# A change to a kernel

A Trainium2 kernel in Tile. Each change is traced through the code before it is run; then its result is given, and at the end why.

## The inputs

From the reference program:

~~~python
kernel_name = 'mk_sandwich_d1_jaxref_r2_b403cd'
_drawn_inputs = setup_inputs
def setup_inputs(seed: int=0):
    np.random.seed(seed)
    _w = jnp.asarray
    def _L0_attn_setup():
        import jax, jax.numpy as jnp
        import numpy as np
        H = 16
        W = 64
        NEG = -1000000000.0
        def _neighborhood(t, nb):
            tp = jnp.pad(t, ((0, 0), (W, W), (0, 0), (0, 0)))
            idx = jnp.arange(nb)[:, None] * W + jnp.arange(3 * W)[None, :]
            return tp[:, idx]
        key = jax.random.key(seed)
        k0, k1, k2 = jax.random.split(key, 3)
        B, N, C = (2, 2048, 512)
        x = jax.random.normal(k0, (B, N, C), dtype=jnp.float32)
        w_qkv = jax.random.normal(k1, (C, 3 * C), dtype=jnp.float32) * 0.02
        w_out = jax.random.normal(k2, (C, C), dtype=jnp.float32) * 0.02
        b_out = jnp.zeros((C,), dtype=jnp.float32)
        return {'x': x, 'w_qkv': w_qkv, 'w_out': w_out, 'b_out': b_out}
    _L0_attn_in = _L0_attn_setup()
    def _L0_ffn_setup():
        import jax, jax.numpy as jnp
        import numpy as np
        B, N, D = (4, 1024, 512)
        SPARSITY = 0.01
        key = jax.random.key(seed)
        k1, k2, k3 = jax.random.split(key, 3)
        x = jax.random.normal(k1, (B, N, D), dtype=jnp.float32)
        spatial = jax.random.normal(k2, (D, D), dtype=jnp.float32) * 0.02
        freq = jnp.fft.fft(spatial, axis=-1)
        k = int(D * SPARSITY)
        mag = jnp.abs(freq)
        kth = jax.lax.top_k(mag, k)[0][:, -1:]
        w_sparse = jnp.where(mag >= kth, freq, 0.0 + 0j)
        bias = jax.random.normal(k3, (D,), dtype=jnp.float32) * 0.01
        return {'x': x, 'w_freq_real': jnp.real(w_sparse).astype(jnp.float32), 'w_freq_imag': jnp.imag(w_sparse).astype(jnp.float32), 'bias': bias}
    _L0_ffn_in = _L0_ffn_setup()
    _d = {'L0_attn_x': _L0_attn_in['x'], 'L0_attn_w_qkv': _L0_attn_in['w_qkv'], 'L0_attn_w_out': _L0_attn_in['w_out'], 'L0_attn_b_out': _L0_attn_in['b_out'], 'L0_ffn_w_freq_real': _L0_ffn_in['w_freq_real'], 'L0_ffn_w_freq_imag': _L0_ffn_in['w_freq_imag'], 'L0_ffn_bias': _L0_ffn_in['bias']}
    _x0 = _d['L0_attn_x']
    _d['L0_attn_x'] = jax.random.normal(jax.random.fold_in(jax.random.key(seed), 1), (2, 8192, 512), dtype=_x0.dtype)
    del _x0
    return _d
def setup_inputs(seed=0):
    import zlib
    import numpy as np
    out = dict(_drawn_inputs(seed))
    spreads = {'L0_attn_b_out': (0.0, 0.1)}
    factors = {'L0_ffn_bias': 8.0}
    for name, (base, spread) in spreads.items():
        noise = np.random.default_rng([zlib.crc32(name.encode()), seed]).standard_normal(out[name].shape)
        drawn = base * np.exp(spread * noise) if base else spread * noise
        out[name] = jnp.asarray(drawn.astype(out[name].dtype))
    for name, factor in factors.items():
        out[name] = (out[name] * factor).astype(out[name].dtype)
    return out
~~~

## The kernel

This version passes the check below.

~~~python
import math
from collections import defaultdict
from contextlib import ExitStack
import numpy as np
import concourse.bass as bass
import concourse.tile as tile
from concourse import mybir
from concourse.masks import make_identity
from concourse._compat import with_exitstack
F32 = mybir.dt.float32
F32R = mybir.dt.float32r
AF = mybir.ActivationFunctionType
ALU = mybir.AluOpType
AX = mybir.AxisListType
P = 128
H = 16
W = 64
HALF = W // 2
EPS = 1e-5
MASKED = -1e30
LOWEST = -3e38
TB = 512
NB = TB // P
WIN = P + W
@with_exitstack
def kernel_body(
    ctx: ExitStack,
    tc: tile.TileContext,
    x: bass.AP,
    w_qkv: bass.AP,
    w_out: bass.AP,
    b_out: bass.AP,
    f_bias: bass.AP,
    xt: bass.AP,
    quads: bass.AP,
    edge_rows: bass.AP,
    edge_cols: bass.AP,
    dft: bass.AP,
    masks: bass.AP,
    fold: bass.AP,
    out: bass.AP,
):
    nc = tc.nc
    B, N, C = x.shape
    DH = C // H
    KC = C // P
    R = P // DH
    NCHUNK = N // TB
    NG = N // W
    SCALE = DH**-0.5
    K0 = NG
    BACK = P - HALF
    KW = NG + BACK + TB + HALF
    const = ctx.enter_context(tc.tile_pool(name="const", bufs=1))
    dram = ctx.enter_context(tc.tile_pool(name="dram", bufs=1, space=bass.MemoryType.DRAM))
    ident = const.tile([P, P], F32, name="ident")
    make_identity(nc, ident)
    identr = const.tile([P, P], F32R, name="identr")
    nc.vector.tensor_copy(identr, ident)
    neghalf = const.tile([P, NB], F32, name="neghalf")
    nc.gpsimd.memset(neghalf, -0.5)
    qkd = [[dram.tile([4, P, N], F32, name=f"qkd_{b}_{c}") for c in range(KC)] for b in range(B)]
    kgd = [dram.tile([KC, 2, P, NG], F32, name=f"kgd_{b}") for b in range(B)]
    vd = [dram.tile([N, C], F32, name=f"vd_{b}") for b in range(B)]
    attd = [dram.tile([KC, 2, P, N], F32, name=f"attd_{b}") for b in range(B)]
    wfd = dram.tile([C, C], F32, name="wfd")
    def passes(ps, pairs):
        terms = []
        for (wh, wl), (mh, ml) in pairs:
            terms += [(wh, mh), (wh, ml), (wl, mh)]
        for i, (w, m) in enumerate(terms):
            nc.tensor.matmul(ps, w, m, start=(i == 0), stop=(i == len(terms) - 1))
    def mean_rstd(pool, mv, n, name):
        r = pool.tile([P, NB], F32, tag="rstd", name=f"rstd_{name}", bufs=6)
        nc.gpsimd.tensor_scalar_add(r[:, :n], mv[:, :, 1], EPS)
        nc.gpsimd.tensor_tensor(r[:, :n], r[:, :n], neghalf[:, :n], ALU.pow)
        return r
    def stats(pool, mv, src, name):
        bs = pool.tile([P, 6], F32, tag="bs", name=f"bs_{name}", bufs=4)
        nc.vector.bn_stats(bs, src)
        nc.vector.bn_aggr(mv, bs)
    order = [(b, n) for b in range(B) for n in range(NCHUNK)]
    NK = len(order)
    units = [(b, n, c) for b, n in order for c in range(KC)]
    NU = len(units)
    ctx.enter_context(tc.manual_schedule())
    early = ctx.enter_context(ExitStack())
    early_ps = ctx.enter_context(ExitStack())
    ps_s = early_ps.enter_context(tc.tile_pool(name="ps_s", bufs=3, space=bass.MemoryType.PSUM))
    ks, qbufs, zd = [], [], []
    fixed, QS, MX = {}, {}, {}
    def inside(u):
        return 0 <= u < NU
    def heads(ap):
        return ap.rearrange("(r d) t -> d r t", d=DH)
    def key_query_tiles(pool, which):
        if "fold" not in fixed:
            fixed["fold"] = pool.tile([P, KW], F32, name="fold_f")
            nc.sync.dma_start(out=fixed["fold"][96:P, :], in_=fold)
        t = fixed["fold"]
        for c in which:
            k = pool.tile([P, R, KW], F32R, name=f"ks_{c}")
            q = pool.tile([P, R, TB], F32R, name=f"qs_{c}")
            nc.gpsimd.memset(q[96:P].bitcast(F32), 0.0)
            nc.vector.tensor_copy(k[96:P], t[96:P, :].unsqueeze(1).to_broadcast([P - 96, R, KW]))
            ks.append(k)
            qbufs.append(q)
    def early_tiles(kp):
        mask = fixed["mask"] = kp.tile([P, 3, WIN], F32, name="mask")
        nc.sync.dma_start(out=mask, in_=masks.rearrange("v q k -> q v k"))
        key_query_tiles(kp, (0, 1))
        zd.append(dram.tile([4, R, TB], F32, name="zd"))
        nc.sync.dma_start(out=zd[0], in_=qbufs[0][96 : 96 + 4].bitcast(F32))
    def load_unit(u, g):
        if not inside(u):
            return
        b, n, c = units[u]
        qs = QS[u] = qbufs[u % len(qbufs)]
        lo, hi = n * TB - BACK, (n + 1) * TB + HALF
        a, z = max(lo, 0), min(hi, N)
        if g == 0:
            nc.sync.dma_start(out=qs[96 : 96 + 4].bitcast(F32), in_=zd[0])
            if a > lo:
                nc.gpsimd.memset(ks[c][0:96, :, K0 : K0 + a - lo].bitcast(F32), 0.0)
            if z < hi:
                nc.gpsimd.memset(ks[c][0:96, :, K0 + z - lo : KW].bitcast(F32), 0.0)
        q, k = [(0, 2), (0, 3), (1, 2)][g]
        rows = slice(g * DH, (g + 1) * DH)
        nc.sync.dma_start(out=qs[rows].bitcast(F32), in_=heads(qkd[b][c][q, :, n * TB : (n + 1) * TB]))
        nc.sync.dma_start(
            out=ks[c][rows, :, K0 + a - lo : K0 + z - lo].bitcast(F32), in_=heads(qkd[b][c][k, :, a:z])
        )
        if n == 0:
            nc.sync.dma_start(out=ks[c][rows, :, 0:NG].bitcast(F32), in_=heads(kgd[b][c, k - 2]))
    def scores(u, i):
        b, n, c = units[u]
        j, r = divmod(i, R)
        if i == 0:
            MX[u] = fixed["wk"].tile([P, NB, 2, R], F32, tag="mx", name=f"mx_{u}", bufs=3)
        mx = MX[u]
        ps = ps_s.tile([P, NB, P], F32, tag="s", name=f"s_{u}_{i}").rearrange("p j q -> p (j q)")
        ps = ps[:, 0 : 2 * WIN].rearrange("p (i w) -> p i w", i=2)
        k = ks[c][:, r, :]
        both = bass.AP(tensor=k.tensor, offset=k.offset, ap=[k.ap[0], [K0 + W + j * P, 2], [1, WIN]])
        nc.tensor.matmul(ps, QS[u][:, r, j * P : (j + 1) * P], both, start=True, stop=True)
        nc.vector.tensor_reduce(mx[:, j, 0, r : r + 1], ps[:, 0, 0:NG], AX.X, ALU.max)
        variant = 0 if n == 0 and j == 0 else 2 if n == NCHUNK - 1 and j == NB - 1 else 1
        junk = fixed["wk"].tile([P, WIN], F32, tag="junk", name=f"junk_{u}_{i}")
        nc.vector.tensor_tensor_reduce(
            junk, ps[:, 1, :], fixed["mask"][:, variant, :], 1.0, LOWEST, ALU.add, ALU.max, mx[:, j, 1, r : r + 1]
        )
    def negate(u):
        mx = MX.pop(u)
        mm = fixed["wk"].tile([P, NB, 2, 2 * R], F32R, tag="mm", name=f"mm_{u}")
        flat = mx.rearrange("p j g r -> p j (g r)")
        nc.vector.tensor_scalar_mul(mm[:, :, 0], flat, -1.0)
        nc.vector.scalar_tensor_tensor(mm[:, :, 1], flat, -1.0, mm[:, :, 0], ALU.mult, ALU.subtract)
        MX[u] = mm
    def maxima(u):
        mm = MX.pop(u)
        pool, tag = (ps_s, "s") if u == 0 else (fixed["ps_n"], "n")
        pm = pool.tile([P, NB, P], F32, tag=tag, name=f"pm_{u}")[0 : 4 * R]
        for j in range(NB):
            nc.tensor.matmul(pm[:, j], mm[:, j].rearrange("p i k -> p (i k)"), identr, start=True, stop=True)
        mr = fixed["wk"].tile([4 * R, TB], F32R, tag="mr", name=f"mr_{u}", bufs=1)
        nc.scalar.copy(mr, pm.rearrange("k j q -> k (j q)"))
        MX[u] = mr
    def store_maxima(u):
        md = dram.tile([4 * R, TB], F32, tag="md", name=f"md_{u}", bufs=3)
        nc.sync.dma_start(out=md, in_=MX.pop(u).bitcast(F32))
        MX[u] = md
    def fold_maxima(u):
        nc.sync.dma_start(
            out=QS[u][96 : 96 + 4].bitcast(F32), in_=MX.pop(u).rearrange("(k r) t -> k r t", r=R)
        )
    with ExitStack() as cx:
        wp = cx.enter_context(tc.tile_pool(name="wp", bufs=1))
        ld = cx.enter_context(tc.tile_pool(name="ld", bufs=2))
        ps_t = cx.enter_context(tc.tile_pool(name="ps_t", bufs=1, space=bass.MemoryType.PSUM))
        ps_m = cx.enter_context(tc.tile_pool(name="ps_m", bufs=4, space=bass.MemoryType.PSUM))
        wh = wp.tile([P, KC, 3 * C], F32R, name="wh")
        wl = wp.tile([P, KC, 3 * C], F32R, name="wl")
        xs, raw, spread, xT, kgs = {}, {}, {}, {}, {}
        def load_x(k):
            if k < NK:
                b, n = order[k]
                xs[k] = ld.tile([P, NB, C], F32, tag="x", name=f"x_{k}", bufs=1)
                nc.sync.dma_start(
                    out=xs[k], in_=x[b, n * TB : (n + 1) * TB, :].rearrange("(j p) c -> p j c", p=P)
                )
        def load_xt(k):
            if k < NK:
                b, n = order[k]
                raw[k] = ld.tile([P, KC, TB], F32, tag="xt", name=f"xt_{k}")
                nc.sync.dma_start(
                    out=raw[k], in_=xt[b, :, n * TB : (n + 1) * TB].rearrange("(k p) t -> p k t", p=P)
                )
        def moments(k):
            st = {}
            def measure(j):
                if j == 0:
                    st["mv"] = ld.tile([P, NB, 2], F32, tag="mv", name=f"mv_{k}")
                stats(ld, st["mv"][:, j], xs[k][:, j], f"x{k}_{j}")
            def finish():
                load_x(k + 1)
                both = st["both"] = ld.tile([P, 2, NB], F32, tag="both", name=f"both_{k}")
                nc.gpsimd.tensor_copy(both[:, 0], st["mv"][:, :, 0])
                nc.gpsimd.tensor_scalar_add(both[:, 1], st["mv"][:, :, 1], EPS)
                nc.gpsimd.tensor_tensor(both[:, 1], both[:, 1], neghalf, ALU.pow)
            def turn():
                pt = ps_t.tile([P, P], F32, tag="t", name=f"pt_{k}")[0 : 2 * NB]
                nc.tensor.transpose(pt, st["both"].rearrange("p i j -> p (i j)"), ident)
                row = ld.tile([2 * NB, P], F32, tag="row", name=f"row_{k}")
                nc.scalar.copy(row, pt)
                rowd = st["rowd"] = dram.tile([2, TB], F32, tag="rowd", name=f"rowd_{k}", bufs=2)
                nc.sync.dma_start(out=rowd.rearrange("i (j t) -> (i j) t", t=P), in_=row)
            def fetch():
                spread[k] = ld.tile([P, 2, TB], F32, tag="spread", name=f"spread_{k}")
                nc.sync.dma_start(out=spread[k], in_=st["rowd"].partition_broadcast(P))
            return [lambda j=j: measure(j) for j in range(NB)] + [finish, turn, fetch]
        def normalize(k, kc):
            t, (mean, r) = raw[k][:, kc], (spread[k][:, i] for i in range(2))
            nc.vector.tensor_tensor(t, t, mean, ALU.subtract)
            nc.gpsimd.tensor_tensor(t, t, r, ALU.mult)
        def split_tokens(k, kc):
            if kc == 0:
                xT[k] = [ld.tile([P, KC, TB], F32R, tag=f"xT{i}", name=f"xT{i}_{k}") for i in range(2)]
            t = raw[k][:, kc]
            hi, lo = (a[:, kc] for a in xT[k])
            nc.scalar.copy(hi, t)
            nc.vector.tensor_tensor(lo, t, hi, ALU.subtract)
            if kc == KC - 1:
                load_xt(k + 2)
        second = moments(1)
        with tc.tile_pool(name="setup", bufs=1, side="right") as sp:
            HC = C // 2
            KH = HC // P
            def load(src, name):
                t = sp.tile(list(src.shape), F32, name=name)
                nc.sync.dma_start(out=t, in_=src)
                return t
            def halves(ap):
                return ap.rearrange("(t p) o -> p t o", p=P)
            def split(src, name):
                hi = sp.tile(list(src.shape), F32R, name=f"{name}_h")
                lo = sp.tile(list(src.shape), F32R, name=f"{name}_l")
                nc.scalar.copy(hi, src)
                nc.vector.tensor_tensor(lo, src, hi, ALU.subtract)
                return hi, lo
            def folded(which, ops):
                q = [load(halves(quads[which, i]), f"quad_{which}_{i}") for i in (0, 3, 1, 2)]
                first, s, d = ops
                nc.vector.tensor_tensor(q[0], q[0], q[1], first)
                nc.vector.tensor_tensor(q[2], q[2], q[3], first)
                nc.vector.tensor_tensor(q[1], q[s[0]], q[s[1]], s[2])
                nc.vector.tensor_tensor(q[3], q[d[0]], q[d[1]], d[2])
                return q[1], q[3]
            er = load(edge_rows.rearrange("(a i) o -> a i o", a=1), "er")
            ec = load(halves(edge_cols), "ec")
            a_cos, b_sin = folded(0, (ALU.add, (0, 2, ALU.add), (0, 2, ALU.subtract)))
            cos = load(halves(dft[0]), "dft_0")
            a_cos, cos = split(a_cos, "ac"), split(cos, "cos")
            a_sin, b_cos = folded(1, (ALU.subtract, (0, 2, ALU.add), (2, 0, ALU.subtract)))
            nc.vector.tensor_tensor(a_sin[0:1, 0], er[:, 0], er[:, 1], ALU.add)
            nc.vector.tensor_tensor(b_cos[:, :, 0], ec[:, :, 0], ec[:, :, 1], ALU.add)
            nc.vector.tensor_tensor(b_sin[:, :, 0], ec[:, :, 2], ec[:, :, 3], ALU.subtract)
            nc.vector.tensor_tensor(b_sin[0:1, 0], er[:, 3], er[:, 2], ALU.subtract)
            sin = load(halves(dft[1]), "dft_1")
            load_x(0)
            a_sin, sin, b_cos, b_sin = (
                split(t, name) for t, name in ((a_sin, "as"), (sin, "sin"), (b_cos, "bc"), (b_sin, "bs"))
            )
            def product(ps, terms, cols):
                passes(
                    ps,
                    [
                        ((a[0][:, k, cols], a[1][:, k, cols]), (f[0][:, k], f[1][:, k]))
                        for a, f in terms
                        for k in range(KH)
                    ],
                )
            pieces = {}
            def load_weights(i, c):
                cols = slice(i * C + c * P, i * C + (c + 1) * P)
                t = pieces[i, c] = sp.tile([P, KC, P], F32, tag="raw", name=f"w_{i}_{c}", bufs=4)
                nc.sync.dma_start(out=t, in_=w_qkv[:, cols].rearrange("(k p) o -> p k o", p=P))
            def split_weights(i, c):
                t = pieces[i, c]
                cols = slice(i * C + c * P, i * C + (c + 1) * P)
                nc.scalar.copy(wh[:, :, cols], t)
                nc.vector.tensor_tensor(wl[:, :, cols], t, wh[:, :, cols], ALU.subtract)
            parts = [(i, c) for c in range(KC) for i in range(2)] + [(2, c) for c in range(KC)]
            for i, p in enumerate(parts[:4]):
                load_weights(*p)
                if i == 1:
                    load_xt(0)
            def weights(i):
                split_weights(*parts[i])
                if i + 4 < len(parts):
                    load_weights(*parts[i + 4])
            first = moments(0)
            todo = [
                [lambda: weights(0), lambda: weights(1)],
                first[5:] + [lambda: load_xt(1)],
                [lambda: weights(2), lambda: weights(3)],
                [lambda: normalize(0, 0), lambda: normalize(0, 1), lambda: weights(4)],
                [lambda: split_tokens(0, 0), lambda: normalize(0, 2), lambda: split_tokens(0, 1), lambda: normalize(0, 3)],
                [lambda: split_tokens(0, 2), lambda: split_tokens(0, 3), lambda: weights(5), *second[:2]],
                [*second[2:5], lambda: weights(6), lambda: weights(7)],
                [lambda i=i: weights(i) for i in range(8, 12)],
            ]
            for step in first[:5]:
                step()
            sums = [sp.tile([P, KH, C], F32R, name=f"sum_{i}") for i in range(4)]
            for c in range(KH):
                cols = slice(c * P, (c + 1) * P)
                for i, terms in enumerate(([(a_cos, cos), (a_sin, sin)], [(b_cos, cos), (b_sin, sin)])):
                    pa = ps_m.tile([P, C], F32, tag="mm", name=f"pa_{c}_{i}")
                    product(pa, terms, cols)
                    hi, lo = sums[2 * i][:, c], sums[2 * i + 1][:, c]
                    nc.scalar.copy(hi, pa)
                    nc.vector.tensor_tensor(lo, pa, hi, ALU.subtract)
                    for step in todo.pop(0):
                        step()
            for d in range(KC):
                cols = slice(d * P, (d + 1) * P)
                pm = ps_m.tile([P, C], F32, tag="mm", name=f"pm_{d}")
                product(pm, [(sums[0:2], cos), (sums[2:4], sin)], cols)
                m = sp.tile([P, C], F32, tag="m", name=f"m_{d}", bufs=2)
                nc.scalar.mul(m, pm, 1.0 / C)
                nc.sync.dma_start(out=wfd[d * P : (d + 1) * P, :], in_=m)
                for step in todo.pop(0):
                    step()
        kpe = early.enter_context(tc.tile_pool(name="kpe", bufs=1, side="right"))
        fixed["wk"] = early.enter_context(tc.tile_pool(name="wke", bufs=2, side="right"))
        wk = cx.enter_context(tc.tile_pool(name="wk", bufs=2, side="right"))
        def project(k, c, st, is_k):
            b, n = order[k]
            hi, lo = xT[k]
            pp = ps_m.tile([P, TB], F32, tag="mm", name=f"pp_{k}_{c}_{is_k}")
            cols = slice(is_k * C + c * P, is_k * C + (c + 1) * P)
            passes(pp, [((wh[:, kc, cols], wl[:, kc, cols]), (hi[:, kc], lo[:, kc])) for kc in range(KC)])
            nc.scalar.copy(st[:, 2 * is_k], pp)
            nc.vector.tensor_tensor(st[:, 2 * is_k + 1], pp, st[:, 2 * is_k], ALU.subtract)
            if is_k:
                G = TB // W
                nc.gpsimd.tensor_copy(kgs[b][:, c, :, n * G : (n + 1) * G], st[:, 2:4, ::W])
                nc.sync.dma_start(
                    out=qkd[b][c][:, :, n * TB : (n + 1) * TB].rearrange("i p t -> p i t"),
                    in_=st.bitcast(F32),
                )
                if n == NCHUNK - 1:
                    nc.sync.dma_start(
                        out=kgd[b][c].rearrange("i p g -> p i g"), in_=kgs[b][:, c].bitcast(F32)
                    )
        def values(k, j):
            b, n = order[k]
            hi, lo = xT[k]
            toks = slice(j * P, (j + 1) * P)
            pv = ps_m.tile([P, C], F32, tag="mm", name=f"pv_{k}_{j}")
            passes(
                pv,
                [((hi[:, kc, toks], lo[:, kc, toks]), (wh[:, kc, 2 * C :], wl[:, kc, 2 * C :])) for kc in range(KC)],
            )
            v = wk.tile([P, C], F32, tag="v", name=f"v_{k}_{j}", bufs=4)
            if j % 2:
                nc.vector.tensor_copy(v, pv)
            else:
                nc.scalar.copy(v, pv)
            nc.sync.dma_start(out=vd[b][n * TB + j * P : n * TB + (j + 1) * P, :], in_=v)
        def beside(k):
            parts = [[] for _ in range(12)]
            if k == 0:
                for i in range(2):
                    parts[1 + i].append(second[5 + i])
            if k + 2 < NK:
                m = moments(k + 2)
                for i, at in enumerate((0, 0, 1, 1, 2, 4, 6)):
                    parts[at].append(m[i])
            if k + 1 < NK:
                for kc in range(KC):
                    parts[3 + 2 * kc].append(lambda kc=kc: normalize(k + 1, kc))
                    parts[5 + 2 * kc].append(lambda kc=kc: split_tokens(k + 1, kc))
            if k == NK - 2:
                parts[0].append(lambda: early_tiles(kpe))
                for u in range(2):
                    for g in range(3):
                        parts[5 + 3 * u + g].append(lambda u=u, g=g: load_unit(u, g))
            if k == NK - 1:
                steps = [lambda i=i: scores(0, i) for i in range(R * NB)] + [lambda: negate(0)]
                steps += [lambda i=i: scores(1, i) for i in range(3)] + [lambda: maxima(0), lambda: store_maxima(0)]
                steps += [lambda i=i: scores(1, i) for i in range(3, 11)] + [lambda: fold_maxima(0)]
                steps += [lambda i=i: scores(1, i) for i in range(11, R * NB)] + [lambda: negate(1)]
                for i, step in enumerate(steps):
                    parts[i * 12 // len(steps)].append(step)
            return parts
        for k, (b, n) in enumerate(order):
            if n == 0:
                kgs[b] = wk.tile([P, KC, 2, NG], F32R, tag="kgs", name=f"kgs_{b}")
            parts = beside(k)
            def aside():
                for step in parts.pop(0):
                    step()
            for c in range(KC):
                st = wk.tile([P, 4, TB], F32R, tag="qk", name=f"qk_{k}_{c}")
                for i in range(2):
                    aside()
                    project(k, c, st, i)
            for j in range(NB):
                aside()
                values(k, j)
    tail = ctx.enter_context(ExitStack())
    with ExitStack() as cx:
        keep = tail.enter_context(tc.tile_pool(name="keep", bufs=1))
        kp = cx.enter_context(tc.tile_pool(name="kp", bufs=1))
        wk = cx.enter_context(tc.tile_pool(name="wk2", bufs=4))
        wv = cx.enter_context(tc.tile_pool(name="wv", bufs=2))
        ps_p = cx.enter_context(tc.tile_pool(name="ps_p", bufs=2, space=bass.MemoryType.PSUM))
        ps_n = fixed["ps_n"] = cx.enter_context(tc.tile_pool(name="ps_n", bufs=2, space=bass.MemoryType.PSUM))
        ps_d = cx.enter_context(tc.tile_pool(name="ps_d", bufs=1, space=bass.MemoryType.PSUM))
        PT, VT, NUM, DEN, VG, RB = {}, {}, {}, {}, {}, {}
        key_query_tiles(kp, (2, 3))
        for g in range(3):
            load_unit(2, g)
        ones = keep.tile([P, 8, DH], F32, name="ones")
        nc.gpsimd.memset(ones, 0.0)
        for j in range(8):
            nc.gpsimd.memset(ones[:, j, j : j + 1], 1.0)
        def load_near(b, n):
            vh = wv.tile([P, C], F32, tag="vh", name=f"vh_{b}_{n}")
            if n == 0:
                nc.gpsimd.memset(vh[0:BACK], 0.0)
                nc.sync.dma_start(out=vh[BACK:P], in_=vd[b][0:HALF, :])
                VG[b] = wv.tile([NG, C], F32, tag="vg", name=f"vg_{b}")
                nc.sync.dma_start(out=VG[b], in_=vd[b].rearrange("(g w) c -> g w c", w=W)[:, 0, :])
            else:
                nc.sync.dma_start(out=vh, in_=vd[b][n * TB - BACK : n * TB + HALF, :])
            vt = wv.tile([P, NB, C], F32, tag="vt", name=f"vt_{b}_{n}")
            VT[b, n] = (vt, vh)
        def load_values(b, n, m):
            vt = VT[b, n][0]
            t0 = n * TB + HALF + m * P
            whole = min(2, (N - t0) // P)
            nc.sync.dma_start(
                out=vt[:, m : m + whole],
                in_=vd[b][t0 : t0 + whole * P, :].rearrange("(m p) c -> p m c", p=P),
            )
            if whole < 2:
                nc.gpsimd.memset(vt[P - HALF :, m + whole], 0.0)
                nc.sync.dma_start(out=vt[0 : P - HALF, m + whole], in_=vd[b][t0 + whole * P :, :])
        class Softmax:
            def __init__(self, u):
                self.u = u
                self.b, self.n, self.c = units[u]
                self.g, self.l = [None, None], [None, None]
                PT[u] = self
            def exp(self, dst, src):
                nc.scalar.activation(dst, src, AF.Exp, scale=SCALE)
            def product(self, ps, r, lo, m, q0, w):
                nc.tensor.matmul(
                    ps, ks[self.c][:, r, lo : lo + m], QS[self.u][:, r, q0 : q0 + w], start=True, stop=True
                )
            def local(self, ps, r, m, q0, w):
                self.product(ps, r, K0 + (m + 1) * P, P, q0, w)
            def glob(self, r):
                pair, i = divmod(r, 2)
                if i == 0:
                    self.g[pair] = wk.tile([NG, 2, TB], F32, tag="ptg", name=f"ptg_{self.u}_{pair}", bufs=4)
                ps = ps_p.tile([P, TB], F32, tag="p", name=f"pg_{self.u}_{r}")
                self.product(ps[0:NG], r, 0, NG, 0, TB)
                self.exp(self.g[pair][:, i], ps[0:NG])
            def first(self, r):
                pair, i = divmod(r, 2)
                if i == 0:
                    self.l[pair] = wk.tile([P, 2, 4 * WIN], F32, tag="ptl", name=f"ptl_{self.u}_{pair}", bufs=4)
                l = self.l[pair][:, i]
                ps = ps_p.tile([P, TB], F32, tag="p", name=f"pa_{self.u}_{r}")
                self.local(ps[:, 0:WIN], r, 0, 0, WIN)
                self.local(ps[:, WIN : 2 * WIN], r, 1, P, WIN)
                self.local(ps[:, 2 * WIN :], r, 3, 3 * P, P)
                self.exp(l[:, W : W + 2 * WIN], ps[:, 0 : 2 * WIN])
                self.exp(l[:, W + 3 * WIN :], ps[:, 2 * WIN :])
            def second(self, pair):
                pl = self.l[pair]
                ps = ps_p.tile([P, TB], F32, tag="p", name=f"pb_{self.u}_{pair}")
                for i in range(2):
                    self.local(ps[:, i * WIN : (i + 1) * WIN], 2 * pair + i, 2, 2 * P, WIN)
                for i in range(2):
                    self.local(ps[:, 2 * WIN + i * W : 2 * WIN + (i + 1) * W], 2 * pair + i, -1, 0, W)
                self.exp(
                    pl[:, :, W + 2 * WIN : W + 3 * WIN], ps[:, 0 : 2 * WIN].rearrange("p (i w) -> p i w", i=2)
                )
                self.exp(pl[:, :, 0:W], ps[:, 2 * WIN :].rearrange("p (i w) -> p i w", i=2))
            def select(self, pair):
                pl = self.l[pair].rearrange("p i w -> p (i w)")
                def part(at, w):
                    return bass.AP(tensor=pl.tensor, offset=pl.offset + at, ap=[pl.ap[0], [WIN, 8], [1, w]])
                def keep(at, w, step, base):
                    nc.gpsimd.affine_select(
                        part(at, w), part(at, w), [[0, 8], [step, w]], ALU.is_ge, 0.0, base=base, channel_multiplier=-step
                    )
                keep(W, P, 1, -1)
                keep(P, W, -1, 0)
                keep(0, W, -1, -W)
                if self.n == 0:
                    nc.gpsimd.memset(self.l[pair][0:BACK, :, 0:W], 0.0)
                if self.n == NCHUNK - 1:
                    nc.gpsimd.memset(self.l[pair][P - HALF :, :, W + 3 * WIN :], 0.0)
            def add(self, ps, fn, start):
                for r in range(R):
                    at, lhsT, rhs = fn(r)
                    dst = ps[r * DH : (r + 1) * DH, at]
                    if len(rhs.shape) == 3:
                        dst = dst.rearrange("p (m w) -> p m w", w=P)[:, :, 0 : rhs.shape[2]]
                    nc.tensor.matmul(dst, lhsT, rhs, start=start, stop=True, skip_group_check=True)
            def head(self, r):
                return slice((self.c * R + r) * DH, (self.c * R + r + 1) * DH)
            def num_g(self):
                NUM[self.u] = keep.tile([P, 2, TB], F32, tag="num", name=f"num_{self.u}", bufs=8)
                ps = ps_n.tile([P, TB], F32, tag="n", name=f"ng_{self.u}")
                vg = VG[self.b]
                self.add(ps, lambda r: (slice(0, TB), vg[:, self.head(r)], self.g[r // 2][:, r % 2]), True)
                nc.scalar.copy(NUM[self.u][:, 0], ps)
            def den_g(self):
                if self.c == 0:
                    DEN[self.b, self.n] = ps_d.tile([P, TB], F32, tag="d", name=f"den_{self.b}_{self.n}")
                self.add(
                    DEN[self.b, self.n],
                    lambda r: (slice(0, TB), ones[0:NG, 2 * self.c], self.g[r // 2][:, r % 2]),
                    self.c == 0,
                )
            def num_l(self, m):
                if m < 0:
                    self.nl = ps_n.tile([P, TB], F32, tag="n", name=f"nl_{self.u}")
                vt, vh = VT[self.b, self.n]
                v = vh if m < 0 else vt[:, m]
                at, src = max(m, 0) * P, W + m * WIN
                w = W if m < 0 else P if m == NB - 1 else WIN
                src = 0 if m < 0 else src
                self.add(
                    self.nl,
                    lambda r: (slice(at, at + w), v[:, self.head(r)], self.l[r // 2][:, r % 2, src : src + w]),
                    m < 0,
                )
                if m == NB - 1:
                    nc.scalar.copy(NUM[self.u][:, 1], self.nl)
            def den_l(self, late):
                first, w = (0, W) if late else (W, P)
                def of(r):
                    l = self.l[r // 2][:, r % 2]
                    return (
                        slice(0, TB),
                        ones[:, 2 * self.c + 1],
                        bass.AP(tensor=l.tensor, offset=l.offset + first, ap=[l.ap[0], [WIN, NB], [1, w]]),
                    )
                self.add(DEN[self.b, self.n], of, False)
        def den_copy(b, n):
            ds = keep.tile([P, TB], F32, tag="ds", name=f"ds_{b}_{n}", bufs=1)
            nc.scalar.copy(ds, DEN.pop((b, n)))
            RB[b, n] = ds
        def den_store(b, n):
            ds = RB[b, n]
            dd = RB[b, n] = dram.tile([R * 8, TB], F32, tag="dd", name=f"dd_{b}_{n}", bufs=2)
            for r in range(R):
                nc.sync.dma_start(out=dd[r * 8 : (r + 1) * 8, :], in_=ds[r * DH : r * DH + 8, :])
        def den_load(b, n):
            dd = RB[b, n]
            dc = RB[b, n] = keep.tile([P, R * 8 * TB // P], F32, tag="dc", name=f"dc_{b}_{n}", bufs=1)
            nc.sync.dma_start(out=dc, in_=dd.rearrange("k (a t) -> (k a) t", t=dc.shape[1]))
        def den_invert(b, n):
            dc = RB[b, n]
            rc = RB[b, n] = keep.tile(list(dc.shape), F32, tag="rc", name=f"rc_{b}_{n}", bufs=1)
            nc.vector.reciprocal(rc, dc)
        def rec_store(b, n):
            rc = RB[b, n]
            rd = dram.tile([R * 8, TB], F32, tag="rd", name=f"rd_{b}_{n}", bufs=2)
            nc.sync.dma_start(out=rd.rearrange("k (a t) -> (k a) t", t=rc.shape[1]), in_=rc)
            rb = keep.tile([P, 8, TB], F32, tag="rb", name=f"rb_{b}_{n}", bufs=1)
            RB[b, n] = (rd, rb)
        def rec_spread(b, n, r):
            rd, rb = RB[b, n]
            nc.sync.dma_start(
                out=rb[r * DH : (r + 1) * DH], in_=rd[r * 8 : (r + 1) * 8, :].partition_broadcast(DH)
            )
        def combine(u, g):
            b, n, c = units[u]
            num, rb = NUM[u], RB[b, n][1]
            eng = nc.vector if g else nc.gpsimd
            eng.tensor_tensor(num[:, g], num[:, g], rb[:, 2 * c + g], ALU.mult)
            if g == 1:
                nc.gpsimd.tensor_tensor(num[:, 1], num[:, 0], num[:, 1], ALU.add)
        def split(u, part):
            hi, lo = (NUM[u][:, i].bitcast(F32R) for i in range(2))
            if part == 0:
                nc.scalar.copy(hi, NUM[u][:, 1])
            else:
                nc.vector.tensor_tensor(lo, NUM[u][:, 1], hi, ALU.subtract)
        def store(u):
            b, n, c = units[u]
            nc.sync.dma_start(
                out=attd[b][c, :, :, n * TB : (n + 1) * TB].rearrange("i p t -> p i t"), in_=NUM.pop(u)
            )
        PLAN = """
            S S g0 ng
            S S mx a0 dg
            S S g1 a1 n- n0
            S S b0 n1
            S S g2 a2 n2
            S S g3 n3 dl
            S S a3 b1
            S S de
        """
        FIRST = """
            g0
            a0 g1
            mx a1 b0
            S S g2
            S S S S a2
            S S S S g3
            S S S S a3
            S S b1
        """
        FINAL = [(0, combine, 0), (1, combine, 1), (4, split, 0), (6, split, 1), (7, store)]
        FIRST_AT = 3
        plan, at_first = ([line.split() for line in p.strip().splitlines()] for p in (PLAN, FIRST))
        later = defaultdict(list)
        load_near(*units[0][0:2])
        for m in (0, 2):
            load_values(*units[0][0:2], m)
        for s in range(NU + 1):
            ops = {}
            if inside(s + 2):
                it = iter(range(R * NB))
                ops["S"] = lambda: scores(s + 2, next(it))
            if inside(s + 1):
                ops["mx"] = lambda: maxima(s + 1)
            if inside(s):
                e = Softmax(s)
                for r in range(R):
                    ops[f"g{r}"] = lambda r=r: e.glob(r)
                    ops[f"a{r}"] = lambda r=r: e.first(r)
                for pair in range(R // 2):
                    ops[f"b{pair}"] = lambda pair=pair: (e.second(pair), e.select(pair))
            if inside(s - 1):
                v = PT.pop(s - 1)
                ops |= {"ng": v.num_g, "dg": v.den_g, "n-": lambda: v.num_l(-1)}
                for m in range(NB):
                    ops[f"n{m}"] = lambda m=m: v.num_l(m)
                ops |= {"dl": lambda: v.den_l(True), "de": lambda: v.den_l(False)}
            also = later.pop(s, []) if s < NU - 1 else []
            also += [(g, lambda g=g: load_unit(s + 3, g)) for g in range(3)]
            if inside(s + 1):
                also += [(2, lambda: store_maxima(s + 1)), (4, lambda: fold_maxima(s + 1))]
                b, n, c = units[s + 1]
                if c == 0:
                    also.append((3, lambda b=b, n=n: load_near(b, n)))
                    also += [(5 + m, lambda b=b, n=n, m=m: load_values(b, n, m)) for m in (0, 2)]
            for i, line in enumerate(plan if s else at_first):
                for op in line:
                    if op in ops:
                        ops[op]()
                for at, fn, *_ in also:
                    if at == i:
                        fn()
            if inside(s + 2):
                negate(s + 2)
            if inside(s - 1) and units[s - 1][2] == KC - 1:
                b, n, c = units[s - 1]
                for slot, at, fn, *args in (
                    (1, 0, den_copy),
                    (1, 1, den_store),
                    (1, 4, den_load),
                    (1, 7, den_invert),
                    (2, 1, rec_store),
                    (2, 4, rec_spread, 0),
                    (2, 5, rec_spread, 1),
                    (2, 6, rec_spread, 2),
                    (2, 7, rec_spread, 3),
                ):
                    if s == NU and fn is den_copy:
                        den_copy(b, n)
                    else:
                        later[s + slot].append((at, lambda fn=fn, args=(b, n, *args): fn(*args)))
                for i in range(KC):
                    for at, fn, *args in FINAL:
                        slot, at = divmod(FIRST_AT * (i == 0) + at, len(plan))
                        u = s - KC + i
                        step = (at, lambda fn=fn, u=u, args=args: fn(u, *args), fn is combine and s < NU)
                        later[s + 3 + i + slot].append(step)
        rest = []
        for s in sorted(later):
            for _, fn, *now in sorted(later[s], key=lambda e: e[0]):
                if now == [True]:
                    fn()
                else:
                    rest.append(fn)
    early_ps.close()
    early.close()
    with ExitStack() as cx:
        kp = cx.enter_context(tc.tile_pool(name="kp3", bufs=1, side="right"))
        la = cx.enter_context(tc.tile_pool(name="la3", bufs=3))
        ld = cx.enter_context(tc.tile_pool(name="ld3", bufs=3))
        wk = cx.enter_context(tc.tile_pool(name="wk3", bufs=2))
        ps_o = cx.enter_context(tc.tile_pool(name="ps_o", bufs=3, space=bass.MemoryType.PSUM))
        ps_t = cx.enter_context(tc.tile_pool(name="ps_t3", bufs=2, space=bass.MemoryType.PSUM))
        ps_f = cx.enter_context(tc.tile_pool(name="ps_f", bufs=3, space=bass.MemoryType.PSUM))
        ah, xs = {}, {}
        def load_att(k):
            if k < NK:
                assert k < NK - 1 or not rest
                b, n = order[k]
                ah[k] = la.tile([P, KC, 2, TB], F32R, tag="att", name=f"att_{k}")
                nc.sync.dma_start(
                    out=ah[k].rearrange("p c i t -> p (c i) t").bitcast(F32),
                    in_=attd[b][:, :, :, n * TB : (n + 1) * TB].rearrange("c i p t -> p (c i) t"),
                )
        def load_x3(k):
            if k < len(order):
                b, n = order[k]
                xs[k] = ld.tile([P, NB, C], F32, tag="x", name=f"x3_{k}")
                nc.sync.dma_start(
                    out=xs[k], in_=x[b, n * TB : (n + 1) * TB, :].rearrange("(j p) c -> p j c", p=P)
                )
        def weights(src, name):
            t = kp.tile([P, KC, C], F32, name=f"{name}_f")
            nc.sync.dma_start(out=t, in_=src.rearrange("(k p) c -> p k c", p=P))
            hi = kp.tile([P, KC, C], F32R, name=f"{name}_h")
            lo = kp.tile([P, KC, C], F32R, name=f"{name}_l")
            def split():
                nc.scalar.copy(hi, t)
                nc.vector.tensor_tensor(lo, t, hi, ALU.subtract)
            return hi, lo, split
        wo = weights(w_out, "wo")
        load_att(0)
        wf = weights(wfd, "wf")
        bo = kp.tile([P, C], F32, name="bo")
        bf = kp.tile([P, C], F32, name="bf")
        nc.sync.dma_start(out=bo, in_=b_out.partition_broadcast(P))
        nc.sync.dma_start(out=bf, in_=f_bias.partition_broadcast(P))
        load_att(1)
        for k in range(3):
            load_x3(k)
        class Block:
            def __init__(self, k, j):
                self.k, self.j, self.name = k, j, f"{k}_{j}"
            def small(self, what, shape):
                return wk.tile([P, *shape], F32, tag=what[:2], name=f"{what}_{self.name}", bufs=8)
            def moments(self, src, which):
                mv = self.small(f"mv{which}", [1, 2])
                stats(wk, mv[:, 0, :], src, f"{which}{self.name}")
                return mv[:, 0, 0:1], mean_rstd(wk, mv, 1, f"{which}{self.name}")[:, 0:1]
            def shift(self, mean, r, which):
                sh = self.small(f"sh{which}", [1])
                nc.gpsimd.tensor_scalar(sh, mean, r, -1.0, ALU.mult, ALU.mult)
                return sh
            def project(self):
                att = ah[self.k]
                toks = slice(self.j * P, (self.j + 1) * P)
                self.po = ps_o.tile([P, C], F32, tag="o", name=f"po_{self.name}")
                passes(
                    self.po, [((att[:, c, 0, toks], att[:, c, 1, toks]), (wo[0][:, c], wo[1][:, c])) for c in range(KC)]
                )
            def aside(self):
                if self.j == 0:
                    load_att(self.k + 2)
                if self.k > 0 and rest:
                    rest.pop(0)()
            def first(self):
                self.t = wk.tile([P, C], F32, tag="t", name=f"t_{self.name}", bufs=3)
                nc.vector.tensor_tensor(self.t, self.po, bo, ALU.add)
                self.m1, self.r1 = self.moments(self.t, "a")
                self.s1 = self.shift(self.m1, self.r1, "a")
            def residual(self):
                self.x1 = xs[self.k][:, self.j, :]
                nc.vector.scalar_tensor_tensor(self.x1, self.t, self.r1, self.x1, ALU.mult, ALU.add)
                self.m2, self.r2 = self.moments(self.x1, "b")
                self.s2 = self.shift(self.m2, self.r2, "b")
            def normalize(self):
                self.xn = wk.tile([P, C], F32, tag="xn", name=f"xn3_{self.name}", bufs=3)
                nc.scalar.activation(self.xn, self.x1, AF.Identity, bias=self.s2, scale=self.r2)
            def transpose(self):
                pt = ps_t.tile([P, KC, P], F32, tag="t", name=f"pt3_{self.name}")
                for kc in range(KC):
                    nc.tensor.transpose(pt[:, kc, :], self.xn[:, kc * P : (kc + 1) * P], ident)
                hi = wk.tile([P, KC, P], F32R, tag="xh", name=f"xh_{self.name}")
                lo = wk.tile([P, KC, P], F32R, tag="xl", name=f"xl_{self.name}")
                nc.scalar.copy(hi, pt)
                nc.vector.tensor_tensor(lo, pt, hi, ALU.subtract)
                self.xT = (hi, lo)
            def ffn(self):
                hi, lo = self.xT
                self.pf = ps_f.tile([P, C], F32, tag="f", name=f"pf_{self.name}")
                passes(self.pf, [((hi[:, c], lo[:, c]), (wf[0][:, c], wf[1][:, c])) for c in range(KC)])
            def last(self):
                self.t2 = wk.tile([P, C], F32, tag="t2", name=f"t2_{self.name}", bufs=3)
                nc.vector.tensor_tensor(self.t2, self.pf, bf, ALU.add)
                m3, self.r3 = self.moments(self.t2, "c")
                s3 = self.shift(m3, self.r3, "c")
                self.s3 = self.small("sumc", [1])
                nc.gpsimd.tensor_tensor(self.s3, s3, self.s1, ALU.add)
            def finish(self):
                b, n = order[self.k]
                nc.scalar.activation(self.t2, self.t2, AF.Identity, bias=self.s3, scale=self.r3)
                nc.gpsimd.tensor_tensor(self.x1, self.x1, self.t2, ALU.add)
                if self.j == NB - 1:
                    nc.sync.dma_start(
                        out=out[b, n * TB : (n + 1) * TB, :].rearrange("(j p) c -> p j c", p=P),
                        in_=xs.pop(self.k),
                    )
                    load_x3(self.k + 3)
        blocks = [Block(k, j) for k in range(len(order)) for j in range(NB)]
        def of(i):
            return blocks[i] if 0 <= i < len(blocks) else None
        wo[2]()
        wf[2]()
        load_att(2)
        for i in range(len(blocks) + 6):
            for back, steps in (
                (3, ("transpose",)),
                (0, ("aside",)),
                (2, ("normalize",)),
                (5, ("finish",)),
                (0, ("project",)),
                (1, ("residual",)),
                (4, ("last",)),
                (3, ("ffn",)),
                (0, ("first",)),
            ):
                blk = of(i - back)
                for step in steps if blk else ():
                    getattr(blk, step)()
_INS = [
    "L0_attn_x",
    "L0_attn_w_qkv",
    "L0_attn_w_out",
    "L0_attn_b_out",
    "L0_ffn_bias",
]
def _folds(re, im):
    n = re.shape[0]
    h = n // 2
    to = slice(n - 1, h, -1)
    quads = np.zeros((2, 4, h, h), re.dtype)
    rows = np.zeros((4, h), re.dtype)
    cols = np.zeros((h, 4), re.dtype)
    for i, w in enumerate((re, im)):
        quads[i, 0] = w[:h, :h]
        quads[i, 1, :, 1:] = w[:h, to]
        quads[i, 2, 1:, :] = w[to, :h]
        quads[i, 3, 1:, 1:] = w[to, to]
        rows[2 * i] = w[h, :h]
        rows[2 * i + 1, 1:] = w[h, to]
        cols[:, 2 * i] = w[:h, h]
        cols[1:, 2 * i + 1] = w[to, h]
    rows[2, 0] = 0
    rows[3, 0] = re[h, h]
    return quads, rows, cols
def _dft(n):
    turn = np.outer(np.arange(n // 2 + 1), np.arange(n)) % n * (2.0 * math.pi / n)
    cos, sin = np.cos(turn), np.sin(turn)
    sin[0] = cos[-1]
    return np.stack([cos[:-1], sin[:-1]]).astype(np.float32)
def _masks():
    q = np.arange(P)[:, None]
    k = np.arange(WIN)[None, :]
    inside = (k >= q) & (k < q + W)
    seen = np.stack([inside & (k >= HALF), inside, inside & (k < P + HALF)])
    return np.where(seen, 0.0, MASKED).astype(np.float32)
def _fold(ng):
    f = np.zeros((P - 96, ng + P + TB), np.float32)
    f[0:4:2, :ng] = 1.0
    f[1:4:2, ng:] = 1.0
    return f
def kernel(**inputs):
    import concourse.bacc as bacc
    from concourse.bass_utils import run_bass_kernel_spmd
    nc = bacc.Bacc("TRN2", target_bir_lowering=False, num_devices=1)
    given = {name: np.ascontiguousarray(inputs[name]) for name in _INS}
    _, N, C = given["L0_attn_x"].shape
    given["xt"] = np.ascontiguousarray(given["L0_attn_x"].transpose(0, 2, 1))
    folds = _folds(np.asarray(inputs["L0_ffn_w_freq_real"]), np.asarray(inputs["L0_ffn_w_freq_imag"]))
    given |= dict(zip(("quads", "rows", "cols"), folds))
    given |= {"dft": _dft(C), "masks": _masks(), "fold": _fold(N // W)}
    arrays, args = {}, []
    for name, a in given.items():
        arrays[f"in_{name}_dram"] = a
        args.append(
            nc.dram_tensor(f"in_{name}_dram", a.shape, mybir.dt.from_np(a.dtype), kind="ExternalInput").ap()
        )
    shape = given["L0_attn_x"].shape
    args.append(nc.dram_tensor("out_0_dram", shape, F32, kind="ExternalOutput").ap())
    with tile.TileContext(nc) as tc:
        kernel_body(tc, *args)
    r = run_bass_kernel_spmd(nc, [arrays], core_ids=[0])
    return r.results[0]["out_0_dram"]
~~~

## The check

Each version is built for the chip and then run in the instruction-level simulator with its race detector on. The run must end, and the outputs must be finite and agree with the reference within bounds. A version can fail by a data race, a semaphore race, a deadlock, NaN or inf, wrong values, a read of memory that it has not written, or a refusal by the build. The simulator fills memory that was never written with NaN and refuses most reads of bytes that still belong to an earlier tile. Tile gives a tile its slot at its first write; tiles of one tag take their slots in the order in which the code first writes them, while other ready work may be reordered; a deadlock over slots is found when the kernel is built. The race detector takes semaphore waits and drains, with what follows from them, as order. Queue order serves between TensorE's matmuls and transposes, except in the row-tile case below; on another engine it does not order a compute instruction's write after an earlier compute instruction's read, whatever the distance. It also counts as data races, when nothing orders them, two engines on one PSUM bank and 32-partition quadrant, reads included; two matmuls from different row tiles of one tiling mode into one bank and quadrant; and two Pool instructions in which different Q7 cores both read or both write the same 16 partitions, the cores being counted from each operand's start partition. A wait on an engine's compute instruction covers its earlier compute instructions. Most reads of SBUF or PSUM bytes last written under another tensor's name are refused, padding included.

## Change 1, to the kernel above

~~~diff
--- before.py
+++ after.py
@@ -620,7 +620,7 @@
             S S S S a3
             S S b1
         """
-        FINAL = [(0, combine, 0), (1, combine, 1), (4, split, 0), (6, split, 1), (7, store)]
+        FINAL = [(0, combine, 0), (1, combine, 1), (6, split, 0), (8, split, 1), (9, store)]
         FIRST_AT = 3
         plan, at_first = ([line.split() for line in p.strip().splitlines()] for p in (PLAN, FIRST))
         later = defaultdict(list)
~~~

### Trace

1. The diff has one hunk, on `FINAL`. `split` part 0 moves from position 4 to 6, part 1 from 6 to 8, and `store` from 7 to 9. Both `combine` entries stay at 0 and 1. It touches the `later` schedule, the lifetime of the tiles of tag `num` (`bufs=8`), and the DRAM tiles `attd`. No shape, PSUM bank or operand is altered.

2. Where do the steps land? `slot, at = divmod(FIRST_AT * (i == 0) + at, len(plan))`, with PLAN of 8 lines.
For i=0 the positions are 3, 4, 9, 11, 12. The combines stay in slot 0, split 0 is at slot 1 line 1, split 1 at slot 1 line 3, and the store at slot 1 line 4.
For i=1..3 they are 0, 1, 6, 8, 9. Split 0 stays in slot 0, but split 1 becomes slot 1 line 0 and the store slot 1 line 1. Before the change, all five of these were in slot 0.

3. Is the order within one unit kept? Combine 0, combine 1, split 0, split 1, store keep rising (iteration, line) pairs. `split` part 0 writes `NUM[u][:, 0]` after combine 1 has read it, and part 1 uses that value later. The arithmetic is the same, so this closes.

4. Does the pool `num` suffice in steady state? `NUM[self.u] = keep.tile(... tag="num" ... bufs=8)` is first written by `nc.scalar.copy(NUM[self.u][:, 0], ps)` in `num_g`, on line 0 of iteration v+1 for unit v. So it is enough that the store of unit u is written before line 0 of iteration u+9.
With s0=4q+4 and u=4q+i, the registration is `later[s + 3 + i + slot]`. For i=0 the store is in iteration 4q+8 = u+8, line 4. For i=1 it is in 4q+9 = u+8, line 1; i=2 and i=3 likewise u+8, line 1. First trip: unit 0 stores in iteration 8, unit 8 takes its slot in iteration 9. Middle trip: unit 61 stores in 69, unit 69 takes its slot in 70. This closes while iterations still drain `later`.

5. Does the draining stop early? `also = later.pop(s, []) if s < NU - 1 else []`. Here B=2, NCHUNK=8192/512=16, KC=4, so NU=128 and s runs 0..128. Iterations 127 and 128 pop nothing; whatever is registered there, the combines apart, is left for `rest`.
Block q=29 registers at s0=120 for units 116..119. Stores now fall in 124 (unit 116), 125 (117), 126 (118) and 127 (119). Before the change unit 119 had split 1 at 126 line 6 and its store at 126 line 7, both popped. Now its split 1 is at 127 line 0 and its store at 127 line 1, neither popped.

6. What follows for the slots? In iteration 128, `inside(s - 1)` holds for unit 127 and line 0 of PLAN calls `ng`. That is the ninth live `num` tile: units 119, 120, ..., 126 occupy all eight slots, because units 120..126 also store only from `rest`. Before the change the live set was 120..127, exactly eight.
So the ACT copy into `num_127` needs the release of `num_119`, whose last accessor is `store(119)`.

7. Could that store still be issued ahead? The drain loop executes at once only entries with `now == [True]`, the combines. The split and store of 119 go through `rest.append(fn)`. They are called from `aside`: `if self.k > 0 and rest: rest.pop(0)()`, well inside the last phase. Before that, phase three puts many ACT copies and activations behind the blocked copy, and Vector work that depends on them: the weight splits and the blocks of k=0.
`split(119, 1)` is on Vector behind that work, under `tc.manual_schedule()`, which stands to keep the written order. ACT waits for the store, the store waits for Vector, and Vector waits for ACT results such as `nc.scalar.copy(hi, t)` in the weight split. That is a cycle. Hoisting the deferred split and store would break it; how `manual_schedule` is built is left out, but its name and the hand-laid plan speak against hoisting.

8. Remaining places. `rest` grows from 40 entries to 42. `assert k < NK - 1 or not rest` is met at `load_att(31)`, called at k=29 after 28*4=112 chances to pop, so it holds. `load_att(29)` at k=27 comes after store 119 would have been popped, so no stale `attd` read is written. `rb` with `bufs=1` is read only by `combine`, whose places are unchanged.

9. The values would be right; the fault is the end of the loop, where unit 119 holds its slot past the `num_g` of unit 127. The wait is on a release that is written only later, so a slot deadlock is forecast at build. The small remaining doubt is a scheduler that reorders.

Verdict before the run: it deadlocks (chance of passing: 6 in 100).

### Result

The version deadlocked.

~~~text
DeadlockException: Deadlock detected!
Tile num_127_35561 (needed by I-35567, InstTensorCopy from kernel.py::523) is waiting for a slot of tag 'num' of pool 'keep' (bufs=8); all of that tag's slots are held by num_119_34059, num_120_34268, num_121_34489, num_122_34705, num_123_34920, num_124_35132, num_125_35336, num_126_35462.
Tile att_3_35837 (needed by I-35838, InstDMACopy from kernel.py::713) is waiting for a slot of tag 'att' of pool 'la3' (bufs=3); all of that tag's slots are held by att_0_35650, att_1_35660, att_2_35674.
If the tiles on a line above must be live at the same time, raise bufs= for their tag or give some of them another tag.
  line 892, in kernel: with tile.TileContext(nc) as tc:
~~~

## Trying a fix

Steps 5 and 6 found it: `num_127` lacks a slot because `num_119` to `num_126` hold all 8, and `store(119)` went to `rest`. The `att_3` line, with `att_0` to `att_2` holding 3 slots, likely follows from that stall. Iteration 127 must drain `later`.

~~~diff
--- before.py
+++ after.py
@@ -648,5 +648,5 @@
                     ops[f"n{m}"] = lambda m=m: v.num_l(m)
                 ops |= {"dl": lambda: v.den_l(True), "de": lambda: v.den_l(False)}
-            also = later.pop(s, []) if s < NU - 1 else []
+            also = later.pop(s, []) if s < NU else []
             also += [(g, lambda g=g: load_unit(s + 3, g)) for g in range(3)]
             if inside(s + 1):
~~~

Iteration 127 now writes `split(119, 1)` on line 0 and `store(119)` on line 1, before `num_g` of unit 127 in iteration 128, leaving 120 to 127 in the 8 slots. It also runs both combines of unit 120 on lines 3 and 4, after the `rec_spread` calls of iteration 126, as in steady state. `rest` returns to 40 entries, so its assert holds. The changed order of the deferred steps is a small risk. Chance of passing: 93 in 100.

The patched version passed the check.

The run confirms that draining iteration 127 frees the slot in time; the `att_3` line is gone too, as the try expected. The patched version was not run on a chip. The patch cures the fault and keeps all of change 1; it gives up deferring unit 120's combines past the loop. "Iteration 127 must drain `later`" is too strong: `bufs=9` for tag `num` is another place, not run and its space not counted.

## Why change 1 failed

The deciding rule, from code and message, is that a slot's release must be reachable without passing its waiter. Before the change the positions 4, 6 and 7 protected these lines: for i=3 every step of `FINAL` stayed in slot 0, so the last unit that has to free a slot ended in an iteration that `later.pop` still drained.

On a chip. The build stops while the instructions are being ordered, so no program exists and nothing reaches a chip.

The trace in hindsight. The forecast was right, and for the real cause. Steps 5 and 6 decided it, and they hold. The recount of `rest` agrees: 12 entries for units 120 to 123 and 28 for the last block make 40, plus two; in the patched version the two are drained in the loop.

Step 7 rested on a guess about `manual_schedule`, whose code is left out; the result settles that the later split and store were not hoisted past the blocked copy. Step 7 did not name the second line of the message, the `att` slots. No second fault showed.

To carry over. When deferred steps move later in a hand-laid pipeline, follow the carry into the next iteration at the last blocks. Check that the loop still drains that iteration, and if it does not, count the live tiles of the tag against `bufs` at each first write that comes before the left-over releases.
